# A change to a kernel

A Trainium2 kernel in Tile. Each change is traced through the code before it is run; then its result is given, and at the end why.

## The inputs

From the reference program:

~~~python
kernel_name = 'mk_sandwich_d1_jaxref_r8_2bfc5d'
~~~

The reference program's inputs, by name, type and shape:

~~~text
L0_attn_x: float32 [8, 512, 128]
L0_attn_wq: float32 [1, 128, 128]
L0_attn_wk: float32 [1, 128, 128]
L0_attn_wv: float32 [1, 128, 128]
L0_attn_wo: float32 [1, 128, 128]
L0_ffn_g1: float32 [128]
L0_ffn_g2: float32 [128]
L0_ffn_w_down: float32 [128, 64]
L0_ffn_wq: float32 [64, 64]
L0_ffn_wk: float32 [64, 64]
L0_ffn_wv: float32 [64, 64]
L0_ffn_w_up: float32 [64, 128]
L0_ffn_router_w: float32 [128, 8]
L0_ffn_w1: float32 [8, 128, 256]
L0_ffn_w2: float32 [8, 256, 128]
L0_ffn_w3: float32 [8, 128, 256]
~~~

## The kernel

This version passes the check below.

~~~python
from contextlib import ExitStack
import concourse.bass as bass
import concourse.tile as tile
from concourse import mybir
from concourse.masks import make_identity
from concourse._compat import with_exitstack
F32 = mybir.dt.float32
BF16 = mybir.dt.bfloat16
AF = mybir.ActivationFunctionType
ALU = mybir.AluOpType
AX = mybir.AxisListType
P = 128
EPS = 1e-5
NEG = -1e30
NEG_BF = -(2.0**100)
@with_exitstack
def kernel_body(
    ctx: ExitStack,
    tc: tile.TileContext,
    x: bass.AP,
    a_wq: bass.AP,
    a_wk: bass.AP,
    a_wv: bass.AP,
    a_wo: bass.AP,
    g1: bass.AP,
    g2: bass.AP,
    w_down: bass.AP,
    f_wq: bass.AP,
    f_wk: bass.AP,
    f_wv: bass.AP,
    w_up: bass.AP,
    router_w: bass.AP,
    w1: bass.AP,
    w2: bass.AP,
    w3: bass.AP,
    rope_a: bass.AP,
    rope_f: bass.AP,
    out: bass.AP,
):
    nc = tc.nc
    B, T, D = x.shape
    NT = T // P
    L = w_down.shape[1]
    H, HD, HP = 16, 4, 32
    NG = H // 4
    HR, S9 = 64, 9 * HD
    E, _, F = w1.shape
    FC = F // P
    GB = B // 2
    GT = GB * NT
    const = ctx.enter_context(tc.tile_pool(name="const", bufs=1))
    keep = ctx.enter_context(tc.tile_pool(name="keep", bufs=1))
    work = ctx.enter_context(tc.tile_pool(name="work", bufs=2))
    deep = ctx.enter_context(tc.tile_pool(name="deep", bufs=4))
    stat = ctx.enter_context(tc.tile_pool(name="stat", bufs=2))
    ps2 = ctx.enter_context(tc.tile_pool(name="ps2", bufs=3, space=bass.MemoryType.PSUM))
    ps1 = ctx.enter_context(tc.tile_pool(name="ps1", bufs=1, space=bass.MemoryType.PSUM))
    po1 = ctx.enter_context(tc.tile_pool(name="po1", bufs=1, space=bass.MemoryType.PSUM))
    def wide(name):
        return ps2.tile([P, 2, 512], F32, tag="wide", name=name)
    def bank(name):
        return ps1.tile([P, 512], F32, tag="bank", name=name)
    x_all = keep.tile([P, B * NT, D], F32, name="x_all")
    for b in range(B):
        nc.sync.dma_start(
            out=x_all[:, b * NT : (b + 1) * NT, :],
            in_=x[b].rearrange("(t p) d -> p t d", p=P),
        )
    wqk = const.tile([P, 2, 2, D], F32, name="wqk")
    for i, w in enumerate((a_wq, a_wk)):
        nc.scalar.dma_start(out=wqk[:, i, 0, :], in_=w[0])
        nc.scalar.dma_start(out=wqk[:, i, 1, 0 : D // 2], in_=w[0][:, D // 2 : D])
        nc.scalar.dma_start(out=wqk[:, i, 1, D // 2 : D], in_=w[0][:, 0 : D // 2])
    ropea = const.tile([P, 2, T], F32, name="ropea")
    nc.scalar.dma_start(out=ropea, in_=rope_a)
    wv = const.tile([P, D], F32, name="wv")
    nc.scalar.dma_start(out=wv, in_=a_wv[0])
    wo = const.tile([P, D], F32, name="wo")
    nc.scalar.dma_start(out=wo, in_=a_wo[0])
    wdown = const.tile([P, L], F32, name="wdown")
    nc.gpsimd.dma_start(out=wdown, in_=w_down)
    wqkv = const.tile([L, 3, L], F32, name="wqkv")
    for i, w in enumerate((f_wq, f_wk, f_wv)):
        nc.gpsimd.dma_start(out=wqkv[:, i, :], in_=w)
    wup = const.tile([L, D], F32, name="wup")
    nc.gpsimd.dma_start(out=wup, in_=w_up)
    wr = const.tile([P, E], F32, name="wr")
    nc.gpsimd.dma_start(out=wr, in_=router_w)
    g1c = const.tile([P, 1], F32, name="g1c")
    nc.gpsimd.dma_start(out=g1c, in_=g1.rearrange("(p o) -> p o", o=1))
    g2c = const.tile([P, 1], F32, name="g2c")
    nc.gpsimd.dma_start(out=g2c, in_=g2.rearrange("(p o) -> p o", o=1))
    ropef = const.tile([P, NT, 2, HD], F32, name="ropef")
    nc.gpsimd.dma_start(out=ropef, in_=rope_f.rearrange("(t p) s d -> p t s d", p=P))
    w1s = const.tile([P, E, F], F32, name="w1s")
    w3s = const.tile([P, E, F], F32, name="w3s")
    w2s = const.tile([P, E, FC, D], F32, name="w2s")
    for s in range(2):
        es = slice(s * E // 2, (s + 1) * E // 2)
        nc.sync.dma_start(out=w1s[:, es, :], in_=w1[es].rearrange("e d f -> d e f"))
        nc.sync.dma_start(out=w3s[:, es, :], in_=w3[es].rearrange("e d f -> d e f"))
        nc.sync.dma_start(
            out=w2s[:, es, :, :], in_=w2[es].rearrange("e (c f) d -> f e c d", f=P)
        )
    ident = const.tile([P, P], F32, name="ident")
    make_identity(nc, ident)
    ident_bf = const.tile([P, P], BF16, name="ident_bf")
    nc.vector.tensor_copy(ident_bf, ident)
    def causal(name, dtype, fill, queries_on_partitions):
        m = const.tile([P, P], dtype, name=name)
        nc.gpsimd.memset(m, 0.0)
        sign = 1 if queries_on_partitions else -1
        nc.gpsimd.affine_select(
            out=m,
            in_=m,
            compare_op=ALU.is_ge,
            fill=fill,
            base=0,
            pattern=[[-sign, P]],
            channel_multiplier=sign,
        )
        return m
    mask_a = causal("mask_a", F32, NEG, True)
    mask_q = causal("mask_q", BF16, NEG_BF, True)
    mask_k = causal("mask_k", BF16, NEG_BF, False)
    order = const.tile([P, E], F32, name="order")
    for e in range(E):
        nc.gpsimd.memset(order[:, e : e + 1], float(E - e))
    def ring(name, n, width, dtype, ones):
        pads = []
        for i in range(n):
            pad = keep.tile([P, NT, 4, width], dtype, name=f"{name}{i}")
            nc.gpsimd.memset(pad, 0.0)
            if ones(i) is not None:
                nc.gpsimd.memset(pad[:, :, :, ones(i)], 1.0)
            pads.append(pad)
        return pads
    qpads = ring("qpad", 3, HR, BF16, lambda i: None)
    kpads = ring("kpad", 2, HR, BF16, lambda i: slice(S9, S9 + 3))
    vpads = ring("vpad", NG, HP, F32, lambda i: slice(i * 2 * HD + HD, i * 2 * HD + HD + 1))
    h_all = keep.tile([P, B * NT, D], F32, name="h_all")
    tT_all = keep.tile([P, B, T], F32, name="tT_all")
    gate_all = keep.tile([P, B * NT, E], F32, name="gate_all")
    def root(dst, src):
        sd = stat.tile([P, src.shape[1]], F32, tag="sd", name="sd")
        nc.scalar.activation(sd, src, AF.Sqrt)
        nc.vector.reciprocal(dst, sd)
    def ln_stats(src, n0, tag, n=GT):
        st = stat.tile([P, n, 6], F32, tag="bnst", name=f"bnst_{tag}_{n0}")
        mv = stat.tile([P, n, 2], F32, tag=f"mv_{tag}", name=f"mv_{tag}_{n0}")
        for i in range(n):
            nc.vector.bn_stats(st[:, i, :], src[:, n0 + i, :])
        for i in range(n):
            nc.vector.bn_aggr(mv[:, i, :], st[:, i, :])
        ve = stat.tile([P, n], F32, tag="ve", name=f"ve_{tag}_{n0}")
        nc.vector.tensor_scalar(ve, mv[:, :, 1], EPS, None, ALU.add)
        rstd = stat.tile([P, n], F32, tag=f"rstd_{tag}", name=f"rstd_{tag}_{n0}")
        root(rstd, ve)
        return mv, rstd
    def ln_apply(dst, src, st, i):
        mv, rstd = st
        nc.vector.tensor_scalar(
            dst, src, mv[:, i, 0:1], rstd[:, i : i + 1], ALU.subtract, ALU.mult
        )
    def rms_stats(src, n0, tag):
        ss = stat.tile([P, GT], F32, tag="ss", name=f"ss_{tag}_{n0}")
        for i in range(GT):
            sq = work.tile([P, D], F32, tag="sq", name=f"sq_{tag}_{n0}_{i}", bufs=1)
            nc.scalar.activation(
                sq, src[:, n0 + i, :], AF.Square, accum_out=ss[:, i : i + 1]
            )
        ve = stat.tile([P, GT], F32, tag="ve", name=f"vr_{tag}_{n0}")
        nc.vector.tensor_scalar(ve, ss, 1.0 / D, EPS, ALU.mult, ALU.add)
        rs = stat.tile([P, GT], F32, tag=f"rms_{tag}", name=f"rms_{tag}_{n0}")
        root(rs, ve)
        return rs
    def transposed(src, name, rows=P):
        ps = bank(name)
        for t in range(NT):
            nc.tensor.transpose(ps[:rows, t * P : (t + 1) * P], src[:, t, :], ident)
        return ps
    def attn_front(b, st):
        xn = work.tile([P, NT, D], F32, tag="xn", name=f"xn_{b}")
        for t in range(NT):
            ln_apply(xn[:, t, :], x_all[:, b * NT + t, :], st, (b % GB) * NT + t)
        ps = transposed(xn, f"xnT_ps_{b}")
        xnT = work.tile([P, T], F32, tag="xnT", name=f"xnT_{b}")
        nc.scalar.copy(xnT, ps)
        roped = []
        for i in range(2):
            pq = wide(f"pq_{b}_{i}")
            for s in range(2):
                nc.tensor.matmul(pq[:, s, :], wqk[:, i, s, :], xnT, start=True, stop=True)
            two = deep.tile([P, 2, T], F32, tag="pk", name=f"two_{b}_{i}", bufs=5)
            nc.vector.tensor_tensor(two, pq, ropea, ALU.mult)
            r = work.tile([P, T], F32, tag=f"roped{i}", name=f"roped_{b}_{i}")
            nc.gpsimd.tensor_tensor(r, two[:, 0, :], two[:, 1, :], ALU.add)
            roped.append(r)
        pv = bank(f"pv_{b}")
        for t in range(NT):
            nc.tensor.matmul(
                pv[:, t * P : (t + 1) * P], xnT[:, t * P : (t + 1) * P], wv, start=True, stop=True
            )
        v = work.tile([P, NT, D], F32, tag="v", name=f"v_{b}")
        nc.scalar.copy(v, pv.rearrange("p (t d) -> p t d", d=D))
        return roped[0], roped[1], v
    def attn_back(b, q, k, v):
        probs = []
        sums = work.tile([P, NT], F32, tag="sums", name=f"sums_{b}")
        for half in range(NT // 2):
            sc = wide(f"sc_{b}_{half}")
            for i in range(2):
                t = 2 * half + i
                n = (t + 1) * P
                nc.tensor.matmul(
                    sc[:, i, :n], q[:, t * P : n], k[:, :n], start=True, stop=False
                )
                nc.tensor.matmul(sc[:, i, t * P : n], ident, mask_a, start=False, stop=True)
            for i in range(2):
                t = 2 * half + i
                n = (t + 1) * P
                nmax = deep.tile([P, 1], F32, tag="nmax", name=f"nmax_{b}_{t}")
                nc.vector.tensor_reduce(nmax, sc[:, i, :n], AX.X, ALU.max, negate=True)
                p = deep.tile([P, T], F32, tag="p", name=f"p_{b}_{t}")
                nc.scalar.activation(
                    p[:, :n], sc[:, i, :n], AF.Exp, bias=nmax, accum_out=sums[:, t : t + 1]
                )
                probs.append(p)
        pT = work.tile([P, NT, T], F32, tag="pT", name=f"pT_{b}", bufs=1)
        for t in range(NT):
            ps = bank(f"pT_ps_{b}_{t}")
            for j in range(t + 1):
                nc.tensor.transpose(
                    ps[:, j * P : (j + 1) * P], probs[t][:, j * P : (j + 1) * P], ident
                )
            nc.vector.tensor_copy(
                pT[:, 0 : t + 1, t * P : (t + 1) * P],
                ps.rearrange("p (j c) -> p j c", c=P)[:, 0 : t + 1, :],
            )
        po = bank(f"po_{b}")
        for j in range(NT):
            nc.tensor.matmul(
                po[:, j * P :], v[:, j, :], pT[:, j, j * P :], start=(j == 0), stop=(j == NT - 1)
            )
        oT = work.tile([P, T], F32, tag="oT", name=f"oT_{b}")
        nc.scalar.copy(oT, po)
        rinv = work.tile([P, NT], F32, tag="rinv", name=f"rinv_{b}")
        nc.vector.reciprocal(rinv, sums)
        pr = bank(f"pr_{b}")
        for t in range(NT):
            nc.tensor.matmul(
                pr[:, t * P : (t + 1) * P], oT[:, t * P : (t + 1) * P], wo, start=True, stop=True
            )
        nc.vector.tensor_tensor(
            h_all[:, b * NT : (b + 1) * NT, :],
            pr.rearrange("p (t d) -> p t d", d=D),
            rinv.unsqueeze(2).to_broadcast([P, NT, D]),
            ALU.mult,
        )
    def between(gr):
        n0 = gr * GT
        st = ln_stats(h_all, n0, "r")
        for i in range(GT):
            ln_apply(h_all[:, n0 + i, :], h_all[:, n0 + i, :], st, i)
        for b in range(GB):
            n = slice(n0 + b * NT, n0 + (b + 1) * NT)
            nc.gpsimd.tensor_tensor(x_all[:, n, :], x_all[:, n, :], h_all[:, n, :], ALU.add)
        st = ln_stats(x_all, n0, "h")
        for i in range(GT):
            ln_apply(h_all[:, n0 + i, :], x_all[:, n0 + i, :], st, i)
        return rms_stats(h_all, n0, "h")
    def split(thirds, x, shape, tag, name, bufs):
        a, b, c = thirds
        nc.gpsimd.tensor_copy(a, x)
        r = work.tile(shape, F32, tag=tag, name=name, bufs=bufs)
        nc.gpsimd.tensor_tensor(r, x, a, ALU.subtract)
        yield
        nc.gpsimd.tensor_copy(b, r)
        nc.gpsimd.tensor_tensor(c, r, b, ALU.subtract)
    made = {}
    def ffn_front(b, rs):
        hs = work.tile([P, NT, D], F32, tag="xn", name=f"hs_{b}")
        for t in range(NT):
            i = (b % GB) * NT + t
            nc.vector.tensor_scalar(
                hs[:, t, :], h_all[:, b * NT + t, :], rs[:, i : i + 1], None, ALU.mult
            )
        yield
        ps = transposed(hs, f"hT_ps_{b}")
        hT = work.tile([P, T], F32, tag="xnT", name=f"hT_{b}")
        nc.scalar.activation(hT, ps, AF.Copy, scale=g1c)
        yield
        pc = bank(f"pc_{b}")
        nc.tensor.matmul(pc[:L, :], wdown, hT, start=True, stop=True)
        cT = work.tile([L, T], F32, tag="cT", name=f"cT_{b}")
        nc.scalar.copy(cT, pc[:L, :])
        yield
        pw = wide(f"pqkv_{b}").rearrange("p a (c n) -> p (a c) n", c=2)
        for t in range(NT):
            nc.tensor.matmul(
                pw[:, t, : 3 * L],
                cT[:, t * P : (t + 1) * P],
                wqkv.rearrange("p a n -> p (a n)"),
                start=True,
                stop=True,
            )
        qk = pw[:, :, : 2 * L].rearrange("p t (h d) -> p t h d", d=HD)
        straight = work.tile([P, NT, 2 * H, HD], F32, tag="straight", name=f"straight_{b}", bufs=1)
        nc.vector.tensor_tensor(
            straight,
            qk,
            ropef[:, :, 0, :].unsqueeze(2).to_broadcast([P, NT, 2 * H, HD]),
            ALU.mult,
        )
        crossed = work.tile([P, NT, 2 * H, HD], F32, tag="crossed", name=f"crossed_{b}", bufs=1)
        for i in range(2):
            nc.vector.tensor_tensor(
                crossed[:, :, :, i::2],
                qk[:, :, :, 1 - i :: 2],
                ropef[:, :, 1, i::2].unsqueeze(2).to_broadcast([P, NT, 2 * H, HD // 2]),
                ALU.mult,
            )
        vs = work.tile([P, NT, H, HD], F32, tag="vs", name=f"vs_{b}")
        nc.scalar.copy(vs, pw[:, :, 2 * L : 3 * L].rearrange("p t (h d) -> p t h d", d=HD))
        yield
        rot = straight
        nc.gpsimd.tensor_tensor(rot, straight, crossed, ALU.add)
        yield
        thirds = work.tile([P, NT, 2 * H, 5 * HD], BF16, tag="thirds", name=f"thirds_{b}")
        yield from split(
            [thirds[:, :, :, i * HD : (i + 1) * HD] for i in range(3)],
            rot,
            [P, NT, 2 * H, HD],
            "crossed",
            f"left_{b}",
            1,
        )
        yield
        nc.gpsimd.tensor_copy(
            thirds[:, :, H : 2 * H, 3 * HD : 5 * HD], thirds[:, :, H : 2 * H, 0 : 2 * HD]
        )
        made[b] = thirds, vs
    class Unit:
        def __init__(self, n):
            self.b, self.g = divmod(n, NG)
            self.n = n
            self.name = f"{self.b}_{self.g}"
            self.p = {}
            self.sc = {}
        def rows(self, pad, first, step):
            for r in range(3):
                nc.gpsimd.tensor_copy(
                    pad[:, :, :, r * 3 * HD : (r + 1) * 3 * HD],
                    made[self.b][0][
                        :, :, first + self.g : first + H : NG, r * step : r * step + 3 * HD
                    ],
                )
        def queries(self):
            self.qpad = qpads[self.n % len(qpads)]
            self.rows(self.qpad, 0, 0)
        def keys(self):
            self.kpad = kpads[self.n % len(kpads)]
            self.rows(self.kpad, H, HD)
        def values(self):
            nc.gpsimd.tensor_copy(
                vpads[self.g][:, :, :, self.g * 2 * HD : self.g * 2 * HD + HD],
                made[self.b][1][:, :, self.g :: NG, :],
            )
        def turned(self, pad, tag, engine, bufs):
            ps = ps1.tile([P, 2, T], BF16, tag="bank", name=f"{tag}_{self.name}_ps")
            for pair in range(2):
                for t in range(NT):
                    nc.tensor.transpose(
                        ps[:, pair, t * P : (t + 1) * P],
                        pad[:, t, 2 * pair : 2 * pair + 2, :].rearrange("p h r -> p (h r)"),
                        ident_bf,
                    )
            sb = deep.tile([P, 2, T], BF16, tag=tag, name=f"{tag}_{self.name}", bufs=bufs)
            if engine is nc.scalar:
                nc.scalar.copy(sb, ps)
            else:
                nc.vector.tensor_copy(sb, ps)
            return sb
        def turn_q(self):
            self.qT = self.turned(self.qpad, "qT", nc.vector, 2)
            self.nm = work.tile([P, NT, 4], F32, tag="nm", name=f"nm_{self.name}")
        def turn_k(self):
            self.kT = self.turned(self.kpad, "kT", nc.scalar, 3)
        def turn_m(self):
            self.mT = self.turned(self.qpad, "mT", nc.scalar, 2)
        def rowwise(self, t, pairs):
            n = (t + 1) * P
            sc = self.sc[t, pairs] = wide(f"sm_{self.name}_{t}_{pairs[0]}")
            for c, pair in enumerate(pairs):
                for i in range(2):
                    at = slice(i * HR, i * HR + S9)
                    nc.tensor.matmul(
                        sc[:, i, c * n : (c + 1) * n],
                        self.qT[at, pair, t * P : n],
                        self.kT[at, pair, :n],
                        start=(c == 0),
                        stop=False,
                    )
        def highest(self, t, pairs):
            n, w = (t + 1) * P, len(pairs)
            sc = self.sc.pop((t, pairs))
            for i in range(2):
                nc.tensor.matmul(
                    sc[:, i, : w * n].rearrange("p (c n) -> p c n", n=n)[:, :, t * P : n],
                    ident_bf,
                    mask_q.unsqueeze(1).to_broadcast([P, w, P]),
                    start=False,
                    stop=True,
                )
            nc.vector.tensor_reduce(
                self.nm[:, t, :].rearrange("p (c i) -> p i c", i=2)[:, :, pairs[0] : pairs[0] + w],
                sc[:, :, : w * n].rearrange("p i (c n) -> p i c n", n=n),
                AX.X,
                ALU.max,
                negate=True,
            )
        def lower(self):
            for _ in split(
                [self.qpad[:, :, :, S9 + i] for i in range(3)],
                self.nm,
                [P, NT, 4],
                "nmr",
                f"nmr_{self.name}",
                2,
            ):
                pass
        def columnwise(self, parts):
            sc = self.sc[parts] = wide(f"sT_{self.name}_{parts[0][0]}_{parts[0][1]}")
            c = 0
            for j, pair in parts:
                n = T - j * P
                for i in range(2):
                    at = slice(i * HR, i * HR + S9 + 3)
                    nc.tensor.matmul(
                        sc[:, i, c : c + n],
                        self.kT[at, pair, j * P : (j + 1) * P],
                        self.mT[at, pair, j * P :],
                        start=(c == 0),
                        stop=False,
                    )
                c += n
        def weights(self, parts):
            sc = self.sc.pop(parts)
            p = deep.tile(
                [P, 2, T], F32, tag="pk", name=f"pk_{self.name}_{parts[0][0]}_{parts[0][1]}", bufs=5
            )
            c = 0
            for j, pair in parts:
                last, c = c, c + T - j * P
                self.p[j, pair] = p[:, :, last:c]
            blocks = sc[:, :, : last + P].rearrange("p i (c n) -> p i c n", n=P)
            for i in range(2):
                nc.tensor.matmul(
                    blocks[:, i, :: max(last // P, 1), :],
                    ident_bf,
                    mask_k.unsqueeze(1).to_broadcast([P, len(parts), P]),
                    start=False,
                    stop=True,
                )
            nc.scalar.activation(p[:, :, :c], sc[:, :, :c], AF.Exp, scale=HD**-0.5)
        def weigh(self, j):
            if (self.g, j) == (0, 0):
                made[self.b] += (po1.tile([P, T], F32, tag="po", name=f"po_{self.b}"),)
            po = made[self.b][2]
            for h in range(4):
                nc.tensor.matmul(
                    po[h * HP : (h + 1) * HP, j * P :],
                    vpads[self.g][:, j, h, :],
                    self.p[j, h // 2][:, h % 2, :],
                    start=(self.g == 0 and j == 0),
                    stop=(self.g == NG - 1 and j == 2),
                )
    def ffn_back(b):
        po = made.pop(b)[2]
        oT = work.tile([P, T], F32, tag="oT", name=f"foT_{b}")
        nc.scalar.copy(oT, po)
        yield
        pn = bank(f"pn_{b}")
        for t in range(NT):
            nc.tensor.transpose(pn[:, t * P : (t + 1) * P], oT[:, t * P : (t + 1) * P], ident)
        pn8 = pn.rearrange("p (n d) -> p n d", d=2 * HD)
        rinv = work.tile([P, NT * H], F32, tag="frinv", name=f"frinv_{b}")
        nc.vector.reciprocal(rinv, pn8[:, :, HD])
        o_nat = work.tile([P, NT, L], F32, tag="o_nat", name=f"o_nat_{b}", bufs=1)
        nc.vector.tensor_tensor(
            o_nat.rearrange("p t (h d) -> p (t h) d", d=HD),
            pn8[:, :, 0:HD],
            rinv.unsqueeze(2).to_broadcast([P, NT * H, HD]),
            ALU.mult,
        )
        yield
        yield
        ps = transposed(o_nat, f"onT_ps_{b}", rows=L)
        onT = work.tile([L, T], F32, tag="cT", name=f"onT_{b}")
        nc.scalar.copy(onT, ps[:L, :])
        yield
        pu = bank(f"pu_{b}")
        for t in range(NT):
            nc.tensor.matmul(
                pu[:, t * P : (t + 1) * P], onT[:, t * P : (t + 1) * P], wup, start=True, stop=True
            )
        n = slice(b * NT, (b + 1) * NT)
        nc.vector.tensor_tensor(
            h_all[:, n, :], h_all[:, n, :], pu.rearrange("p (t d) -> p t d", d=D), ALU.add
        )
    def route(gr):
        n0 = gr * GT
        rs = rms_stats(h_all, n0, "t")
        yield
        logits = work.tile([P, GT, E], F32, tag="logits", name=f"logits_{gr}")
        for bb in range(GB):
            b = gr * GB + bb
            ts = work.tile([P, NT, D], F32, tag="xn", name=f"ts_{b}")
            for t in range(NT):
                i = bb * NT + t
                nc.vector.tensor_scalar(
                    ts[:, t, :], h_all[:, n0 + i, :], rs[:, i : i + 1], None, ALU.mult
                )
            yield
            ps = transposed(ts, f"tT_ps_{b}")
            nc.scalar.activation(tT_all[:, b, :], ps, AF.Copy, scale=g2c)
            yield
            pl = bank(f"pl_{b}")
            for t in range(NT):
                nc.tensor.matmul(
                    pl[:, t * E : (t + 1) * E],
                    tT_all[:, b, t * P : (t + 1) * P],
                    wr,
                    start=True,
                    stop=True,
                )
            nc.vector.tensor_copy(
                logits[:, bb * NT : (bb + 1) * NT, :],
                pl[:, : NT * E].rearrange("p (t e) -> p t e", e=E),
            )
            yield
        def tmp(tag):
            return work.tile([P, GT, E], F32, tag=tag, name=f"{tag}_{gr}")
        def one(tag):
            return work.tile([P, GT], F32, tag=tag, name=f"{tag}_{gr}")
        def spread(a):
            return a.unsqueeze(2).to_broadcast([P, GT, E])
        orders = order.unsqueeze(1).to_broadcast([P, GT, E])
        tt, red = nc.vector.tensor_tensor, nc.vector.tensor_reduce
        top = one("top")
        red(top, logits, AX.X, ALU.max)
        tt(logits, logits, spread(top), ALU.subtract)
        probs = tmp("probs")
        nc.scalar.activation(probs, logits, AF.Exp)
        yield
        total = one("total")
        red(total, probs, AX.X, ALU.add)
        rtotal = one("rtotal")
        nc.vector.reciprocal(rtotal, total)
        tt(probs, probs, spread(rtotal), ALU.mult)
        def first_of_largest(src, n):
            m = one(f"m{n}")
            red(m, src, AX.X, ALU.max)
            eq = tmp("eq")
            tt(eq, src, spread(m), ALU.is_equal)
            tt(eq, eq, orders, ALU.mult)
            f = one("f")
            red(f, eq, AX.X, ALU.max)
            oh = tmp(f"oh{n}")
            tt(oh, eq, spread(f), ALU.is_equal)
            return m, oh
        yield
        m1, oh1 = first_of_largest(probs, 1)
        yield
        rest = tmp("rest")
        nc.vector.scalar_tensor_tensor(rest, oh1, -2.0, probs, ALU.mult, ALU.add)
        m2, oh2 = first_of_largest(rest, 2)
        yield
        tt(oh1, oh1, oh2, ALU.add)
        tt(oh1, oh1, probs, ALU.mult)
        tt(m1, m1, m2, ALU.add)
        rm = one("rm")
        nc.vector.reciprocal(rm, m1)
        tt(gate_all[:, n0 : n0 + GT, :], oh1, spread(rm), ALU.mult)
    def experts(b):
        def hidden(e):
            hid = deep.tile([P, FC, T], F32, tag="pk", name=f"hid_{b}_{e}", bufs=5)
            for c in range(FC):
                ph = wide(f"ph_{b}_{e}_{c}")
                for i, w in enumerate((w1s, w3s)):
                    nc.tensor.matmul(
                        ph[:, i, :],
                        w[:, e, c * P : (c + 1) * P],
                        tT_all[:, b, :],
                        start=True,
                        stop=True,
                    )
                sil = deep.tile([P, T], F32, tag="p", name=f"sil_{b}_{e}_{c}")
                nc.scalar.activation(sil, ph[:, 0, :], AF.Silu)
                nc.vector.tensor_tensor(hid[:, c, :], sil, ph[:, 1, :], ALU.mult)
            return hid
        def collect(e, hid):
            py = bank(f"py_{b}_{e}")
            for t in range(NT):
                for c in range(FC):
                    nc.tensor.matmul(
                        py[:, t * P : (t + 1) * P],
                        hid[:, c, t * P : (t + 1) * P],
                        w2s[:, e, c, :],
                        start=(c == 0),
                        stop=(c == FC - 1),
                    )
            for t in range(NT):
                n = b * NT + t
                nc.vector.scalar_tensor_tensor(
                    h_all[:, n, :],
                    py[:, t * P : (t + 1) * P],
                    gate_all[:, n, e : e + 1],
                    h_all[:, n, :],
                    ALU.mult,
                    ALU.add,
                )
        pending = None
        for e in range(E):
            hid = hidden(e)
            if pending is not None:
                collect(*pending)
            pending = (e, hid)
        collect(*pending)
    def finish(b):
        st = ln_stats(h_all, b * NT, "o", NT)
        y = work.tile([P, NT, D], F32, tag="xn", name=f"y_{b}")
        for t in range(NT):
            ln_apply(y[:, t, :], h_all[:, b * NT + t, :], st, t)
        nc.gpsimd.tensor_tensor(y, y, x_all[:, b * NT : (b + 1) * NT, :], ALU.add)
        nc.sync.dma_start(out=out[b].rearrange("(t p) d -> p t d", p=P), in_=y)
    sts = [ln_stats(x_all, 0, "x")]
    roots = []
    front = attn_front(0, sts[0])
    sts.append(ln_stats(x_all, GT, "x"))
    for b in range(B):
        after = attn_front(b + 1, sts[(b + 1) // GB]) if b + 1 < B else None
        attn_back(b, *front)
        front = after
        if b == GB:
            roots.append(between(0))
    for _ in ffn_front(0, roots[0]):
        pass
    roots.append(between(1))
    side, later = [], []
    def aside():
        for tasks in (side, later):
            while tasks:
                try:
                    return next(tasks[0])
                except StopIteration:
                    tasks.pop(0)
    N = B * NG
    units = [Unit(n) for n in range(N)]
    def period(n):
        def of(i):
            return units[i] if 0 <= i < N else None
        before, u, v, w = of(n - 1), of(n), of(n + 1), of(n + 2)
        A, C, AC = (0,), (1,), (0, 1)
        if u and u.g == 2 and u.b + 2 < B:
            side.append(ffn_front(u.b + 2, roots[(u.b + 2) // GB]))
        if v:
            v.rowwise(3, A)
            v.highest(3, A)
        if w:
            w.values()
            w.queries()
        if before:
            before.weigh(1)
            before.weigh(3)
        if u:
            u.turn_m()
        if v:
            v.rowwise(3, C)
            v.highest(3, C)
        if before:
            before.weigh(2)
            if before.g == NG - 1:
                side.insert(0, ffn_back(before.b))
                if before.b == GB - 1:
                    later.append(route(0))
        aside()
        if v:
            v.rowwise(2, A)
        if u:
            u.columnwise(((0, 0),))
            u.weights(((0, 0),))
        if v:
            v.highest(2, A)
        if w:
            w.keys()
        aside()
        if v:
            v.rowwise(2, C)
        if u:
            u.columnwise(((0, 1),))
            u.weights(((0, 1),))
        if v:
            v.highest(2, C)
        if w:
            w.turn_q()
        if v:
            v.rowwise(1, AC)
        if u:
            u.columnwise(((1, 0), (3, 0)))
            u.weights(((1, 0), (3, 0)))
        if v:
            v.highest(1, AC)
        aside()
        if v:
            v.rowwise(0, AC)
        if u:
            u.columnwise(((1, 1), (3, 1)))
            u.weights(((1, 1), (3, 1)))
        if v:
            v.highest(0, AC)
            v.lower()
        if w:
            w.turn_k()
        if u:
            u.columnwise(((2, 0), (2, 1)))
            u.weights(((2, 0), (2, 1)))
            u.weigh(0)
        aside()
    with tc.manual_schedule():
        side.append(ffn_front(1, roots[0]))
        for w in units[:1]:
            w.values()
            w.queries()
            w.keys()
            w.turn_q()
            w.turn_k()
        for n in range(-1, N + 1):
            period(n)
        while side or later:
            aside()
    experts(0)
    for _ in route(1):
        pass
    for b in range(1, B):
        experts(b)
        finish(b - 1)
    finish(B - 1)
_INS = [
    "L0_attn_x",
    "L0_attn_wq",
    "L0_attn_wk",
    "L0_attn_wv",
    "L0_attn_wo",
    "L0_ffn_g1",
    "L0_ffn_g2",
    "L0_ffn_w_down",
    "L0_ffn_wq",
    "L0_ffn_wk",
    "L0_ffn_wv",
    "L0_ffn_w_up",
    "L0_ffn_router_w",
    "L0_ffn_w1",
    "L0_ffn_w2",
    "L0_ffn_w3",
]
_OUTS = [((8, 512, 128), "float32")]
def _tables(length, width, head):
    import numpy as np
    f = np.float32
    pos = np.arange(length, dtype=f)
    half = width // 2
    freq = np.power(f(10000.0), -np.arange(half, dtype=f) / f(half)).astype(f)
    rad = (freq[:, None] * pos[None, :]).astype(f)
    cos, sin = np.cos(rad), np.sin(rad)
    mult = f(width ** (-0.5))
    rope_a = np.stack([np.concatenate([cos, cos]), np.concatenate([-sin, sin])], axis=1) * mult
    inv = (f(1.0) / np.power(f(10000.0), np.arange(0, head, 2, dtype=f) / f(head))).astype(f)
    ang = (pos[:, None] * inv[None, :]).astype(f)
    cos, sin = np.repeat(np.cos(ang), 2, axis=1), np.repeat(np.sin(ang), 2, axis=1)
    sin[:, 0::2] *= -1
    rope_f = np.stack([cos, sin], axis=1)
    return np.ascontiguousarray(rope_a, dtype=f), np.ascontiguousarray(rope_f, dtype=f)
def kernel(**inputs):
    import numpy as _np
    import concourse.bacc as _bacc
    import concourse.tile as _tile
    from concourse import mybir as _mybir
    from concourse.bass_utils import run_bass_kernel_spmd as _run
    nc = _bacc.Bacc("TRN2", target_bir_lowering=False, num_devices=1)
    arrays, args = {}, []
    _, length, width = inputs["L0_attn_x"].shape
    rope_a, rope_f = _tables(length, width, inputs["L0_ffn_wq"].shape[0] // 16)
    given = [(name, inputs[name]) for name in _INS] + [("rope_a", rope_a), ("rope_f", rope_f)]
    for name, value in given:
        a = _np.ascontiguousarray(value)
        arrays[f"in_{name}_dram"] = a
        args.append(nc.dram_tensor(f"in_{name}_dram", a.shape, _mybir.dt.from_np(a.dtype), kind="ExternalInput").ap())
    for i, (shape, dtype) in enumerate(_OUTS):
        dt = _mybir.dt.from_np(_np.dtype(dtype))
        args.append(nc.dram_tensor(f"out_{i}_dram", shape, dt, kind="ExternalOutput").ap())
    with _tile.TileContext(nc) as tc:
        kernel_body(tc, *args)
    r = _run(nc, [arrays], core_ids=[0])
    got = tuple(r.results[0][f"out_{i}_dram"] for i in range(len(_OUTS)))
    return got[0]
~~~

## The check

Each version is built for the chip and then run in the instruction-level simulator with its race detector on. The run must end, and the outputs must be finite and agree with the reference within bounds. A version can fail by a data race, a semaphore race, a deadlock, NaN or inf, wrong values, a read of memory that it has not written, or a refusal by the build. The simulator fills memory that was never written with NaN and refuses most reads of bytes that still belong to an earlier tile. Tile gives a tile its slot at its first write; tiles of one tag take their slots in the order in which the code first writes them, while other ready work may be reordered; a deadlock over slots is found when the kernel is built.

## Change 1, to the kernel above

~~~diff
--- before.py
+++ after.py
@@ -6,6 +6,7 @@
 from concourse._compat import with_exitstack
 F32 = mybir.dt.float32
 BF16 = mybir.dt.bfloat16
+I32 = mybir.dt.int32
 AF = mybir.ActivationFunctionType
 ALU = mybir.AluOpType
 AX = mybir.AxisListType
@@ -141,70 +142,84 @@
     h_all = keep.tile([P, B * NT, D], F32, name="h_all")
     tT_all = keep.tile([P, B, T], F32, name="tT_all")
     gate_all = keep.tile([P, B * NT, E], F32, name="gate_all")
-    def root(dst, src):
-        sd = stat.tile([P, src.shape[1]], F32, tag="sd", name="sd")
-        nc.scalar.activation(sd, src, AF.Sqrt)
-        nc.vector.reciprocal(dst, sd)
-    def ln_stats(src, n0, tag, n=GT):
+    def root(x, tag):
+        ts, tt = nc.vector.tensor_scalar, nc.vector.tensor_tensor
+        n = x.shape[1]
+        y = stat.tile([P, n], F32, tag=f"root_{tag}", name=f"root_{tag}")
+        a = stat.tile([P, n], F32, tag="newton", name=f"newton_{tag}")
+        ts(a.bitcast(I32), x.bitcast(I32), 1, None, ALU.logical_shift_right)
+        ts(y.bitcast(I32), a.bitcast(I32), -1.0, float(0x5F3759DF), ALU.mult, ALU.add)
+        for _ in range(3):
+            tt(a, y, y, ALU.mult)
+            tt(a, a, x, ALU.mult)
+            ts(a, a, -0.5, 1.5, ALU.mult, ALU.add)
+            tt(y, y, a, ALU.mult)
+        return y
+    def moments(src, n0, tag, n=NT):
         st = stat.tile([P, n, 6], F32, tag="bnst", name=f"bnst_{tag}_{n0}")
         mv = stat.tile([P, n, 2], F32, tag=f"mv_{tag}", name=f"mv_{tag}_{n0}")
         for i in range(n):
             nc.vector.bn_stats(st[:, i, :], src[:, n0 + i, :])
         for i in range(n):
             nc.vector.bn_aggr(mv[:, i, :], st[:, i, :])
+        return mv
+    def ln_stats(src, n0, tag, n=NT):
+        mv = moments(src, n0, tag, n)
         ve = stat.tile([P, n], F32, tag="ve", name=f"ve_{tag}_{n0}")
         nc.vector.tensor_scalar(ve, mv[:, :, 1], EPS, None, ALU.add)
-        rstd = stat.tile([P, n], F32, tag=f"rstd_{tag}", name=f"rstd_{tag}_{n0}")
-        root(rstd, ve)
-        return mv, rstd
+        return mv, root(ve, tag)
     def ln_apply(dst, src, st, i):
         mv, rstd = st
         nc.vector.tensor_scalar(
             dst, src, mv[:, i, 0:1], rstd[:, i : i + 1], ALU.subtract, ALU.mult
         )
-    def rms_stats(src, n0, tag):
-        ss = stat.tile([P, GT], F32, tag="ss", name=f"ss_{tag}_{n0}")
-        for i in range(GT):
+    def rms_stats(src, n0, tag, n=NT):
+        ss = stat.tile([P, n], F32, tag="ss", name=f"ss_{tag}_{n0}")
+        for i in range(n):
             sq = work.tile([P, D], F32, tag="sq", name=f"sq_{tag}_{n0}_{i}", bufs=1)
             nc.scalar.activation(
                 sq, src[:, n0 + i, :], AF.Square, accum_out=ss[:, i : i + 1]
             )
-        ve = stat.tile([P, GT], F32, tag="ve", name=f"vr_{tag}_{n0}")
+        ve = stat.tile([P, n], F32, tag="ve", name=f"vr_{tag}_{n0}")
         nc.vector.tensor_scalar(ve, ss, 1.0 / D, EPS, ALU.mult, ALU.add)
-        rs = stat.tile([P, GT], F32, tag=f"rms_{tag}", name=f"rms_{tag}_{n0}")
-        root(rs, ve)
-        return rs
+        return root(ve, tag)
     def transposed(src, name, rows=P):
         ps = bank(name)
         for t in range(NT):
             nc.tensor.transpose(ps[:rows, t * P : (t + 1) * P], src[:, t, :], ident)
         return ps
-    def attn_front(b, st):
+    def attend(b):
+        n0 = b * NT
+        tiles = slice(n0, n0 + NT)
+        st = ln_stats(x_all, n0, "x")
         xn = work.tile([P, NT, D], F32, tag="xn", name=f"xn_{b}")
         for t in range(NT):
-            ln_apply(xn[:, t, :], x_all[:, b * NT + t, :], st, (b % GB) * NT + t)
+            ln_apply(xn[:, t, :], x_all[:, n0 + t, :], st, t)
+        yield
         ps = transposed(xn, f"xnT_ps_{b}")
         xnT = work.tile([P, T], F32, tag="xnT", name=f"xnT_{b}")
         nc.scalar.copy(xnT, ps)
+        yield
         roped = []
         for i in range(2):
             pq = wide(f"pq_{b}_{i}")
             for s in range(2):
                 nc.tensor.matmul(pq[:, s, :], wqk[:, i, s, :], xnT, start=True, stop=True)
-            two = deep.tile([P, 2, T], F32, tag="pk", name=f"two_{b}_{i}", bufs=5)
+            two = work.tile([P, 2, T], F32, tag="two", name=f"two_{b}_{i}", bufs=1)
             nc.vector.tensor_tensor(two, pq, ropea, ALU.mult)
-            r = work.tile([P, T], F32, tag=f"roped{i}", name=f"roped_{b}_{i}")
+            r = work.tile([P, T], F32, tag=f"roped{i}", name=f"roped_{b}_{i}", bufs=1)
             nc.gpsimd.tensor_tensor(r, two[:, 0, :], two[:, 1, :], ALU.add)
             roped.append(r)
+            yield
+        q, k = roped
         pv = bank(f"pv_{b}")
         for t in range(NT):
             nc.tensor.matmul(
                 pv[:, t * P : (t + 1) * P], xnT[:, t * P : (t + 1) * P], wv, start=True, stop=True
             )
-        v = work.tile([P, NT, D], F32, tag="v", name=f"v_{b}")
+        v = work.tile([P, NT, D], F32, tag="v", name=f"v_{b}", bufs=1)
         nc.scalar.copy(v, pv.rearrange("p (t d) -> p t d", d=D))
-        return roped[0], roped[1], v
-    def attn_back(b, q, k, v):
+        yield
         probs = []
         sums = work.tile([P, NT], F32, tag="sums", name=f"sums_{b}")
         for half in range(NT // 2):
@@ -226,6 +241,7 @@
                     p[:, :n], sc[:, i, :n], AF.Exp, bias=nmax, accum_out=sums[:, t : t + 1]
                 )
                 probs.append(p)
+            yield
         pT = work.tile([P, NT, T], F32, tag="pT", name=f"pT_{b}", bufs=1)
         for t in range(NT):
             ps = bank(f"pT_ps_{b}_{t}")
@@ -237,6 +253,7 @@
                 pT[:, 0 : t + 1, t * P : (t + 1) * P],
                 ps.rearrange("p (j c) -> p j c", c=P)[:, 0 : t + 1, :],
             )
+            yield
         po = bank(f"po_{b}")
         for j in range(NT):
             nc.tensor.matmul(
@@ -246,29 +263,48 @@
         nc.scalar.copy(oT, po)
         rinv = work.tile([P, NT], F32, tag="rinv", name=f"rinv_{b}")
         nc.vector.reciprocal(rinv, sums)
+        yield
         pr = bank(f"pr_{b}")
         for t in range(NT):
             nc.tensor.matmul(
                 pr[:, t * P : (t + 1) * P], oT[:, t * P : (t + 1) * P], wo, start=True, stop=True
             )
         nc.vector.tensor_tensor(
-            h_all[:, b * NT : (b + 1) * NT, :],
+            h_all[:, tiles, :],
             pr.rearrange("p (t d) -> p t d", d=D),
             rinv.unsqueeze(2).to_broadcast([P, NT, D]),
             ALU.mult,
         )
-    def between(gr):
-        n0 = gr * GT
+        yield
         st = ln_stats(h_all, n0, "r")
-        for i in range(GT):
+        yield
+        for i in range(NT):
             ln_apply(h_all[:, n0 + i, :], h_all[:, n0 + i, :], st, i)
-        for b in range(GB):
-            n = slice(n0 + b * NT, n0 + (b + 1) * NT)
-            nc.gpsimd.tensor_tensor(x_all[:, n, :], x_all[:, n, :], h_all[:, n, :], ALU.add)
-        st = ln_stats(x_all, n0, "h")
-        for i in range(GT):
-            ln_apply(h_all[:, n0 + i, :], x_all[:, n0 + i, :], st, i)
-        return rms_stats(h_all, n0, "h")
+        nc.gpsimd.tensor_tensor(x_all[:, tiles, :], x_all[:, tiles, :], h_all[:, tiles, :], ALU.add)
+        yield
+        yield
+        mv = moments(x_all, n0, "h")
+        ve = stat.tile([P, 2 * NT], F32, tag="ve2", name=f"ve2_{b}")
+        nc.vector.tensor_scalar(ve[:, :NT], mv[:, :, 1], EPS, None, ALU.add)
+        nc.vector.tensor_scalar(ve[:, NT:], mv[:, :, 1], 1.0 + EPS, EPS**2, ALU.mult, ALU.add)
+        both = root(ve, "h")
+        shift = stat.tile([P, NT], F32, tag="shift", name=f"shift_{b}")
+        nc.vector.scalar_tensor_tensor(
+            shift, mv[:, :, 0], -1.0, both[:, NT:], ALU.mult, ALU.mult
+        )
+        yield
+        hs = work.tile([P, NT, D], F32, tag="xn", name=f"hs_{b}")
+        for t in range(NT):
+            ln_apply(h_all[:, n0 + t, :], x_all[:, n0 + t, :], (mv, both), t)
+            nc.scalar.activation(
+                hs[:, t, :],
+                x_all[:, n0 + t, :],
+                AF.Identity,
+                bias=shift[:, t : t + 1],
+                scale=both[:, NT + t : NT + t + 1],
+            )
+        yield
+        yield from ffn_front(b, hs)
     def split(thirds, x, shape, tag, name, bufs):
         a, b, c = thirds
         nc.gpsimd.tensor_copy(a, x)
@@ -278,14 +314,7 @@
         nc.gpsimd.tensor_copy(b, r)
         nc.gpsimd.tensor_tensor(c, r, b, ALU.subtract)
     made = {}
-    def ffn_front(b, rs):
-        hs = work.tile([P, NT, D], F32, tag="xn", name=f"hs_{b}")
-        for t in range(NT):
-            i = (b % GB) * NT + t
-            nc.vector.tensor_scalar(
-                hs[:, t, :], h_all[:, b * NT + t, :], rs[:, i : i + 1], None, ALU.mult
-            )
-        yield
+    def ffn_front(b, hs):
         ps = transposed(hs, f"hT_ps_{b}")
         hT = work.tile([P, T], F32, tag="xnT", name=f"hT_{b}")
         nc.scalar.activation(hT, ps, AF.Copy, scale=g1c)
@@ -510,7 +539,7 @@
         )
     def route(gr):
         n0 = gr * GT
-        rs = rms_stats(h_all, n0, "t")
+        rs = rms_stats(h_all, n0, "t", GT)
         yield
         logits = work.tile([P, GT, E], F32, tag="logits", name=f"logits_{gr}")
         for bb in range(GB):
@@ -634,19 +663,6 @@
             ln_apply(y[:, t, :], h_all[:, b * NT + t, :], st, t)
         nc.gpsimd.tensor_tensor(y, y, x_all[:, b * NT : (b + 1) * NT, :], ALU.add)
         nc.sync.dma_start(out=out[b].rearrange("(t p) d -> p t d", p=P), in_=y)
-    sts = [ln_stats(x_all, 0, "x")]
-    roots = []
-    front = attn_front(0, sts[0])
-    sts.append(ln_stats(x_all, GT, "x"))
-    for b in range(B):
-        after = attn_front(b + 1, sts[(b + 1) // GB]) if b + 1 < B else None
-        attn_back(b, *front)
-        front = after
-        if b == GB:
-            roots.append(between(0))
-    for _ in ffn_front(0, roots[0]):
-        pass
-    roots.append(between(1))
     side, later = [], []
     def aside():
         for tasks in (side, later):
@@ -662,8 +678,8 @@
             return units[i] if 0 <= i < N else None
         before, u, v, w = of(n - 1), of(n), of(n + 1), of(n + 2)
         A, C, AC = (0,), (1,), (0, 1)
-        if u and u.g == 2 and u.b + 2 < B:
-            side.append(ffn_front(u.b + 2, roots[(u.b + 2) // GB]))
+        if u and u.g == 0 and u.b + 2 < B:
+            side.append(attend(u.b + 2))
         if v:
             v.rowwise(3, A)
             v.highest(3, A)
@@ -673,6 +689,7 @@
         if before:
             before.weigh(1)
             before.weigh(3)
+        aside()
         if u:
             u.turn_m()
         if v:
@@ -704,6 +721,7 @@
             v.highest(2, C)
         if w:
             w.turn_q()
+        aside()
         if v:
             v.rowwise(1, AC)
         if u:
@@ -722,13 +740,20 @@
             v.lower()
         if w:
             w.turn_k()
+        aside()
         if u:
             u.columnwise(((2, 0), (2, 1)))
             u.weights(((2, 0), (2, 1)))
             u.weigh(0)
         aside()
     with tc.manual_schedule():
-        side.append(ffn_front(1, roots[0]))
+        first, second = attend(0), attend(1)
+        for _ in range(8):
+            next(first)
+        while 0 not in made:
+            next(first, None)
+            next(second, None)
+        side.append(second)
         for w in units[:1]:
             w.values()
             w.queries()
~~~

### Trace

1. The diff, hunk by hunk.
 - `I32` is a new dtype name.
 - `root` drops `AF.Sqrt` plus reciprocal for a bit estimate and three Newton rounds on VectorE. Its tiles are `root_{tag}` and `newton` in `stat` (2 slots).
 - `moments` is split out of `ln_stats`, and the default count becomes NT=4.
 - `attn_front`, `attn_back` and `between` merge into the generator `attend(b)`. `two` leaves tag `pk` for its own tag with 1 slot; `roped0/1` and `v` drop to 1 slot.
 - The RMS scale of h is folded into `both[:, NT:]` and `shift`; `hs` comes from ScalarE `AF.Identity`.
 - `ffn_front` takes `hs`; `route` passes GT.
 - The upfront loop is gone. `attend(u.b+2)` is queued at g == 0, three `aside()` calls are added per period, and the start steps two generators.

2. Is the new root correct? `ts(a.bitcast(I32), x.bitcast(I32), 1, None, ALU.logical_shift_right)` works on raw bits; the Trainium skill (DVE scalar operands) says logical shifts are exact there. The next line computes 0x5F3759DF minus a in fp32 and writes int32. Values near 1.6e9 round to within about 64 units out of 2^23 per binade, a relative error near 1e-5, far below the estimate's own 3.4%. Newton takes 3.4e-2 to about 1.7e-3, 5e-6, then fp32 level. `ts(a, a, -0.5, 1.5, ...)` with y·y·x gives the right update, and `tt(y, y, a, ALU.mult)` applies it. Arguments are positive: `ve` has at least EPS added, and the second half at least EPS². How the builder encodes the integer immediate 1 is not printed; the plain reading is bits 0x1. That is a residual risk, not a fault found.

3. Is the folded RMS the same formula? Before, h = (x−m)/sqrt(var+e), mean(h²) = var/(var+e), and the scale was 1/sqrt(var/(var+e)+e). The product is (x−m)/sqrt(var+e·var+e²). The new line `ve[:, NT:]` is var·(1+EPS)+EPS². These agree. `shift` is mean·(−1)·`both[:, NT:]`, and Identity computes scale·x+bias, so hs = (x−m)·scale. Indices NT+t run 4..7 in an 8-wide tile. `ln_apply(..., (mv, both), t)` takes columns 0..3, the plain LN root. Both halves of `ve` are written before `root(ve, "h")`. Bias and scale are [128,1] SBUF pointers, which ScalarE accepts.

4. Segments of `attend`, counted by yields: 1 xn; 2 xnT; 3–4 roped; 5 v; 6–7 p and sums; 8–11 pT; 12 oT; 13 h_all; 14 r stats; 15 x_all add; 16 empty; 17 h stats; 18 hs; 19 hT; 20 cT; 21 straight, crossed, vs; 22 rot; 23 thirds and first split half; 24 second half; 25 the rest and `made[b]`. There are 24 yields.

5. Can slots cross in the opening? First runs segments 1–8, then trip k runs first 8+k and second k, k=1..17.
 - `roped0` (1 slot): second writes at k=3; first's last read is segment 7.
 - `v` (1 slot): second writes at k=5; first reads last in segment 12, which is k=4.
 - `p` (4 slots): second writes at k=6; first reads last in segment 11, k=3.
 - `pT` (1 slot): second writes at k=8; first is done at k=4.
 - `xn` (2 slots): xn_0, xn_1 at k=1, hs_0 at k=10; xn_0 was last read in segment 2.
 - `xnT` (2 slots): hT_0 at k=11, after xnT_0's last read in segment 5.
 - `mv_h` and `root_h`: first at k=9, second at k=17, two slots.

 At k=17 first ends with `made[0]`, and second has done segment 17. No holder is read after its slot's next owner is first written.

6. Does `made[b]` arrive before units ask for it? Each period has 7 asides. Period −1 runs second's 18–24. In period 0 the first aside hits the end of second, sets `made[1]` and, through the `while`, runs attend(2) segment 1. `w` first needs b=1 at n=2, so it is met. Attend(2) runs 21 segments in periods 0–2 and ends at the fourth aside of period 3; it is needed at n=6.

7. Middle trip, period 4: attend(3) is appended, aside 1 runs segment 1, then `side.insert(0, ffn_back(...))` places ffn_back(0), whose 4 yields take asides 2–5. Aside 6 ends it and runs attend(3) segment 2. Periods 5–7 reach segment 24, and aside 1 of period 8 sets `made[3]`, needed at n=10. The count is 24+4=28 asides per four periods, so this repeats exactly; attend(7) ends in aside 1 of period 24, needed at n=26.

8. Could `route(0)` be preempted while holding `ts` in tag `xn`, so that xn and hs of an attend need its slot? `later` is reached only when `side` is empty. Route is queued in period 16; attends fill `side` until period 24's first aside, and the last append is at b=5, period 20. Only ffn_back can interrupt route afterwards, and it touches oT, cT, frinv, o_nat and bank, never `xn`. No crossing arises. Its h_all inputs come from ffn_back(0..3), finished in period 16.

9. Remaining slots. `thirds_b` (2 slots): thirds_2 is written in period 3; thirds_0 is last read by unit 3's keys at n=1. vs_2 in period 2 follows unit 3's values at n=1. `po` (1 slot): po_{b+1} is first written by `u.weigh(0)` at the end of period 4(b+1), after ffn_back(b) copied it at aside 2. ffn_back falls between attend segments 1 and 2, so neither oT nor cT is held by the attend.

10. PSUM: `ps2` 6 banks, `ps1` 1, `po1` 1, unchanged. Every `bank` and `wide` tile of `attend` is drained before its yield. The new asides sit after `weigh(3)`, `turn_q` and `turn_k`; at each, every rowwise has had its `highest` and every columnwise its `weights`, so no wide tile is held. po's accumulation has its own bank.

11. Space: `two` adds 4 KiB per partition; roped0, roped1 and v each give back 2 KiB. The small stat tiles change little, so the total shrinks.

12. Data order: gpsimd adds into `x_all` before `moments(x_all, ...)`, and ScalarE's and VectorE's later reads are of the same tile, so Tile's tracked dependencies order them. `y` in `finish` still uses the summed `x_all`.

13. Weighing: no fault was followed to a failure. The riskiest new access is the 1-slot and 2-slot tags shared by overlapping generators, above all `xn` between `route` and `attend`; it is closed by `if u and u.g == 0 and u.b + 2 < B` together with the 28-aside count. The integer immediate of the shift stays as residual doubt. The forecast is that the version should pass.

Verdict before the run: it passes the check (chance of passing: 86 in 100).

### Result

The version passed the check. It also gave the right result on a Trainium2 chip.

## Why change 1 passed

A near version deadlocked:

~~~text
DeadlockException: Deadlock detected!
Tile pT_ps_0_1_339 (needed by I-340, InstMatmult from kernel.py::249) is waiting for a slot of tag 'bank' of pool 'ps1' (bufs=1); all of that tag's slots are held by pv_1_332.
Tile v_1_337 (needed by I-338, InstTensorCopy from kernel.py::221) is waiting for a slot of tag 'v' of pool 'work' (bufs=1); all of that tag's slots are held by v_0_278.
If the tiles on a line above must be live at the same time, raise bufs= for their tag or give some of them another tag.
  line 827, in kernel: with _tile.TileContext(nc) as tc:
~~~

From that version to this one:

~~~diff
--- before.py
+++ after.py
@@ -749,5 +749,5 @@
     with tc.manual_schedule():
         first, second = attend(0), attend(1)
-        for _ in range(3):
+        for _ in range(8):
             next(first)
         while 0 not in made:
~~~

The tightest place is the opening, where `attend(0)` and `attend(1)` are interleaved over tags with one slot. `v` has `bufs=1`, is written in segment 5, and is last read by the `po` matmuls in segment 12.

With `for _ in range(8):`, trip k runs segment 8+k of `first`, then segment k of `second`. The reads of `v_0` are issued at k=4, and `v_1` is written at k=5. A lead of seven would still put the reads first, within trip 5 (not run).

With `range(3)`, `first` runs segment 3+k. At k=5 it issues `pT_ps_0_0`, then `second` issues `pv_1` and the copy into `v_1`. That copy waits for `v_0`, so `pv_1` keeps the single `bank` slot. At k=6 `pT_ps_0_1` needs that slot, while the `po` matmuls that free `v_0` come only at k=9, behind the pT work. The message names exactly these: `pT_ps_0_1` waits on `pv_1_332`, and `v_1_337` waits on `v_0_278`.

The deciding rule is that a held slot frees only after its tile's last access and that first writes of one tag follow code order; that order comes from the stated check, and the held slots from the message. The lead comes from the code. The near version gave no program; the passing version was right on the chip.

The trace in hindsight. The forecast was right. Step 5 decided it: its `v` line, k=5 against k=4, recounts correctly and is the margin that the near version loses. The 25 segments, seven asides per period and 28 asides per four periods also recount.

Step 13 ranks `xn` between `route` and `attend` as riskiest and does not name `for _ in range(8):`, the line that keeps `v` and `bank` from closing a cycle. Step 5 used that line's lead without following what `pv_1` would hold meanwhile.

Step 2 left the encoding of the shift's integer immediate open, since no printed line shows it; the right result in the simulator and on the chip settles it for this kernel.

To carry over. Where two generators are interleaved over one-slot tags, run the trips by hand and check that the leader's last read of each tile is issued before the follower's first write of that tag, and what PSUM slot a blocked copy would hold meanwhile.
